# A change to a kernel

A Trainium2 kernel in raw Bass. Each change is traced through the code before it is run; then its result is given, and at the end why.

## The inputs

From the reference program:

~~~python
kernel_name = 'mk_cond_resid_d1_seqx_r2_f8b336'
_drawn_inputs = setup_inputs
def setup_inputs(seed: int=0):
    np.random.seed(seed)
    _w = jnp.asarray
    def _rec_inputs():
        import jax
        import jax.numpy as jnp
        _rk = jax.random.key(seed)
        x = -0.000125 + 0.9999 * jax.random.normal(jax.random.fold_in(_rk, 1), (4, 1024, 1024), jnp.float32)
        _lenS = 1024 - jax.random.randint(jax.random.fold_in(_rk, 7), (4,), 0, max(1, 1024 // 4) + 1, jnp.int32)
        _lenS2 = 1024 - jax.random.randint(jax.random.fold_in(_rk, 8), (4,), 0, max(1, 1024 // 4) + 1, jnp.int32)
        cond_2048 = 7.82532e-05 + 0.0100527 * jax.random.normal(jax.random.fold_in(_rk, 11), (4, 1024), jnp.float32)
        return (x, cond_2048)
    x, cond_2048 = _rec_inputs()
    def _L0_cond_setup():
        import jax, jax.numpy as jnp
        import numpy as np
        NUM_BLOCKS = 8
        NUM_LAYERS = 4
        EPS = 1e-06
        key = jax.random.key(seed)
        ks = jax.random.split(key, 6)
        B, S, H = (4, 2048, 1024)
        inputs = jax.random.normal(ks[0], (B, S, H), dtype=jnp.float32)
        query_vectors = jax.random.normal(ks[1], (NUM_LAYERS, H), dtype=jnp.float32) * 0.01
        lim = float(np.sqrt(6.0 / (H + H)))
        Wk = jax.random.uniform(ks[2], (H, H), minval=-lim, maxval=lim, dtype=jnp.float32)
        Wo = jax.random.uniform(ks[3], (H, H), minval=-lim, maxval=lim, dtype=jnp.float32)
        rms_weight = jnp.ones((H,), dtype=jnp.float32)
        ln_gamma = jnp.ones((H,), dtype=jnp.float32)
        ln_beta = jnp.zeros((H,), dtype=jnp.float32)
        return {'inputs': inputs, 'layer_idx': 1, 'rms_weight': rms_weight, 'query_vectors': query_vectors, 'Wk': Wk, 'Wo': Wo, 'ln_gamma': ln_gamma, 'ln_beta': ln_beta}
    _L0_cond_all = _L0_cond_setup()
    _L0_cond_in = {k: v for k, v in _L0_cond_all.items() if k in ('rms_weight', 'Wk', 'Wo', 'ln_gamma', 'ln_beta')}
    del _L0_cond_all
    return {'x': x, 'cond_2048': cond_2048, 'L0_cond_rms_weight': _L0_cond_in['rms_weight'], 'L0_cond_Wk': _L0_cond_in['Wk'], 'L0_cond_Wo': _L0_cond_in['Wo'], 'L0_cond_ln_gamma': _L0_cond_in['ln_gamma'], 'L0_cond_ln_beta': _L0_cond_in['ln_beta']}
def setup_inputs(seed=0):
    import zlib
    import numpy as np
    out = dict(_drawn_inputs(seed))
    spreads = {'L0_cond_rms_weight': (1.0, 0.6),
     'L0_cond_ln_gamma': (1.0, 0.2),
     'L0_cond_ln_beta': (0.0, 0.1)}
    factors = {}
    for name, (base, spread) in spreads.items():
        noise = np.random.default_rng([zlib.crc32(name.encode()), seed]).standard_normal(out[name].shape)
        drawn = base * np.exp(spread * noise) if base else spread * noise
        out[name] = jnp.asarray(drawn.astype(out[name].dtype))
    for name, factor in factors.items():
        out[name] = (out[name] * factor).astype(out[name].dtype)
    return out
~~~

## The kernel

This version passes the check below. Parts that the changes do not touch are left out, as marked.

~~~python
import concourse.bass as bass
from concourse import mybir
from contextlib import ExitStack
F32 = mybir.dt.float32
BF16 = mybir.dt.bfloat16
ALU = mybir.AluOpType
ACT = mybir.ActivationFunctionType
AX = mybir.AxisListType
LAYER = 1
NUM_BLOCKS = 8
EPS = 1e-6
def kernel_body(
    nc: bass.Bass,
    x: bass.AP,
    cond: bass.AP,
    rms_weight: bass.AP,
    Wk: bass.AP,
    Wo: bass.AP,
    gamma: bass.AP,
    beta: bass.AP,
    out: bass.AP,
):
    B, S, H = x.shape
    P = 128
    NT = S // P
    HC = H // P
    HALF = H // 2
    QK = H // 4
    G = 4
    NG = NT // G
    KR = 32
    KU = 24
    ROW_M, ROW_ONE, ROW_P = 9, 18, 21
# ... lines 34 to 36 left out
    BLOCKS = [0, 2, 4, 6, 1, 3, 5, 7]
    wk_dram = Wk.rearrange("(k p) h -> p k h", p=P)
    wo_dram = Wo.rearrange("(k p) h -> p k h", p=P)
    with ExitStack() as ctx:
        def sb(name, shape, dt=F32):
            return ctx.enter_context(nc.sbuf_tensor(name, shape, dt))
        def pb(name, shape, dt=F32):
            return ctx.enter_context(nc.psum_tensor(name, shape, dt))
        def sem(name):
            return ctx.enter_context(nc.semaphore(name))
        X = sb("X", [P, B * NT * H])
        WkT = sb("WkT", [P, HC, H])
        WoT = sb("WoT", [P, HC, H])
        Pb = sb("Pb", [P, 2 * H])
        x2 = sb("x2", [P, 2, H])
        K3 = 3 * KR
        ROWS = sb("ROWS", [P, 2 * H], BF16)
        RA = ROWS[KR:2 * KR, 0:H]
        C_AT = (0, 2 * KR)
        rT = sb("rT", [P, HC, 32])
        RB = sb("RB", [P, HALF])
        LT = sb("LT", [K3, G * P], BF16)
        identF = sb("identF", [P, P])
        identB = sb("identB", [P, P], BF16)
        MC = sb("MC", [P, HC, KR], BF16)
# ... lines 62 to 68 left out
        GB = sb("GB", [P, 2, HC])
# ... lines 70 to 78 left out
        negmu = sb("negmu", [P, B * NT])
        sqs = sb("sqs", [P, B * NT])
        r0 = sb("r0", [P, B * NT])
        var = sb("var", [P, G])
        nt1 = sb("nt1", [P, G])
        nt2 = sb("nt2", [P, G])
        RM = sb("RM", [P, G, 2])
        RMd = sb("RMd", [P, G, 2])
        SM = sb("SM", [P, G, KR], BF16)
# ... lines 88 to 94 left out
        psC = pb("psC", [P, H])
        psB = pb("psB", [P, H])
        ps6 = pb("ps6", [P, HALF])
# ... lines 98 to 119 left out
        rt_copied = sem("rt_copied")
        k_done = sem("k_done")
        v_done = sem("v_done")
# ... lines 123 to 136 left out
        p_ready = sem("p_ready")
        nmu_step = sem("nmu_step")
        rowsum_done = sem("rowsum_done")
        x2_done = sem("x2_done")
        sq_done = sem("sq_done")
        r0_step = sem("r0_step")
        stat_step = sem("stat_step")
        lt_psum = sem("lt_psum")
        lt_ready = sem("lt_ready")
        a_ready = sem("a_ready")
        c_ready = sem("c_ready")
        mult_done = sem("mult_done")
        final_done = sem("final_done")
        N_CONST = 2
        ROW_STEPS = 20
        STAT_STEPS = 9
        BASE = {c: 7 * (c - 2) for c in range(1, B)}
        block = ctx.enter_context(nc.Block())
        def x_tile(b, j, lo=0, n=H):
            return X[:, bass.ds((b * NT + j) * H + lo, n)]
        @block.sync
        def _(sp):
            def stage(b):
                return X[:, b * NT * H:(b + 1) * NT * H].rearrange("p (n h) -> p n h", h=H)
            def load_x(b, f):
                n = slice(f * NT // 2, (f + 1) * NT // 2)
                sp.dma_start(stage(b)[:, n, :], x_dram[b][:, n, :]).then_inc(x_landed[b][f], 16)
            load_x(0, 0)
            for at, src in ((0, gamma), (HC, beta)):
                sp.dma_start(x2[at:at + HC, 0, 0:P], src.rearrange("(c p) -> c p", p=P)).then_inc(small_landed, 16)
            for at, src in ((0, cond[LAYER, :]), (QK, rms_weight)):
                sp.dma_start(x2[0:4, 1, at:at + QK], src.rearrange("(q k) -> q k", q=4)).then_inc(small_landed, 16)
            load_x(0, 1)
            for dram, at, landed in ((wk_dram, 2, wk_landed), (wo_dram, 3, wo_landed)):
                for m in range(4):
                    k0 = BLOCKS[2 * m]
                    sp.dma_start(stage(at)[:, k0:k0 + 3:2, :], dram[:, k0:k0 + 3:2, :]).then_inc(landed[m], 16)
            load_x(1, 0)
            load_x(1, 1)
            sp.wait_ge(w_psum, 2 * HC)
            load_x(2, 0)
            load_x(2, 1)
            sp.wait_ge(w_psum, 4 * HC)
            load_x(3, 0)
            load_x(3, 1)
            with sp.Fori(0, B * NT // 2 - 1) as i:
                sp.wait_ge(final_done, 2 * i + 2)
                sp.dma_start(out_dram[:, bass.ds(2 * i, 2), :],
                             X[:, bass.ds(2 * i * H, 2 * H)].rearrange("p (n h) -> p n h", h=H)).then_inc(stored, 16)
            for t in range(B * NT - 2, B * NT):
                sp.wait_ge(final_done, t + 1)
                sp.dma_start(out_dram[:, t, :], X[:, t * H:(t + 1) * H]).then_inc(stored, 16)
            sp.wait_ge(stored, 16 * (B * NT // 2 + 1))
        @block.gpsimd
        def _(pool):
            pool.memset(ones[:, :], 0.0).then_inc(const_step, 1)
            pool.wait_ge(const_step, 1)
            pool.memset(ones[:, 3:4], 1.0).then_inc(ones_ready, 1)
            pool.memset(ROWS[0:K3, :], 0.0).then_inc(rows_zeroed, 1)
            pool.memset(identF[:, :], 0.0).then_inc(const_step, 1)
            pool.memset(fold[:, :], 0.0).then_inc(const_step, 1)
            pool.memset(qmask[:, :], 1.0).then_inc(const_step, 1)
            pool.memset(eps_col[:, :], EPS).then_inc(consts_done, 1)
            pool.memset(quad, 1.0).then_inc(const_step, 1)
            pool.wait_ge(const_step, 5)
            pool.affine_select(out=identF[:, :], in_=identF[:, :], compare_op=ALU.not_equal, fill=1.0,
                               base=0, pattern=[[-1, P]], channel_multiplier=1).then_inc(const_step, 1)
            pool.affine_select(out=qmask[:, :], in_=qmask[:, :], compare_op=ALU.is_ge, fill=0.0,
                               base=0, pattern=[[-32, 4]], channel_multiplier=1).then_inc(const_step, 1)
            pool.affine_select(out=quad, in_=quad, compare_op=ALU.is_ge, fill=0.0,
                               base=0, pattern=[[1, P]], channel_multiplier=-32).then_inc(const_step, 1)
            pool.wait_ge(const_step, 8)
            pool.affine_select(out=qmask[:, :], in_=qmask[:, :], compare_op=ALU.is_ge, fill=0.0,
                               base=31, pattern=[[32, 4]], channel_multiplier=-1).then_inc(const_step, 1)
            pool.affine_select(out=quad, in_=quad, compare_op=ALU.is_ge, fill=0.0,
                               base=31, pattern=[[-1, P]], channel_multiplier=32).then_inc(const_step, 1)
            for q in range(4):
                if q:
                    pool.wait_ge(const_step, 10 + q)
                pool.affine_select(out=fold[:, :], in_=fold[:, :], compare_op=ALU.not_equal, fill=1.0,
                                   base=-32 * q, pattern=[[-1, 32]], channel_multiplier=1).then_inc(const_step, 1)
            pool.wait_ge(const_step, 14)
            pool.memset(fence[:, :], 0.0).then_inc(consts_done, 1)
            def add_p(b):
                for j in range(NT):
                    if not (isinstance(b, int) and b == 0 and j < 2):
                        pool.wait_ge(sq_done, b * NT + j - 1)
                    pool.tensor_tensor(x2[:, j % 2, :], x_tile(b, j), Pb[:, bass.ds((b % 2) * H, H)],
                                       ALU.add).then_inc(x2_done, 1)
            pool.wait_ge(p_ready, 1)
            add_p(0)
            with pool.Fori(1, B) as b:
                pool.wait_ge(p_ready, b + 1)
                add_p(b)
        @block.scalar
        def _(act):
            act.preload_act_table_set("natural_log_exp_and_others")
            def rowsum(b, j):
                if j % (NT // 2) == 0:
                    act.wait_ge(x_landed[b][j // (NT // 2)], 16)
                if b or j:
                    act.wait_ge(rowsum_done, b * NT + j)
                act.activation(rowjunk[:, :], x_tile(b, j), ACT.Copy, scale=-1.0 / H,
                               accum_out=negx[:, bass.ds(b * NT + j, 1)]).then_inc(rowsum_done, 1)
            def r_copy(b):
                act.wait_ge(r_summed, b + 1)
                if b:
                    act.wait_ge(rt_psum, b)
                act.activation(RB[:, :], psB[:, 0:HALF], ACT.Copy).then_inc(r_copied, 1)
            def v_copy(b):
                act.wait_ge(v_done, b + 1)
                act.activation(Pb[:, bass.ds((b % 2) * H + HALF, QK)], psB[:, HALF:HALF + QK],
                               ACT.Copy).then_inc(v_copied, 1)
            def kk_sum(b):
                act.wait_ge(k_done, b + 1)
                if b >= 2:
                    act.wait_ge(x2_done, (b - 1) * NT)
                act.activation(Pb[:, bass.ds((b % 2) * H, QK)], psB[:, 0:QK], ACT.Square,
                               accum_out=st[:, 1:2]).then_inc(kk_summed, 1)
            def key_rms(b):
                act.wait_ge(row_step, ROW_STEPS * b + 2)
                act.activation(sc[1], sc[0], ACT.Ln).then_inc(row_act, 1)
                act.wait_ge(row_act, 4 * b + 1)
                act.activation(sc[2], sc[1], ACT.Exp, scale=-0.5).then_inc(row_act, 1)
            def softmax_exp(b):
                act.wait_ge(row_step, ROW_STEPS * b + 8)
                act.activation(sc[6], sc[5], ACT.Exp, accum_out=sc[7][:, 0:1]).then_inc(row_act, 2)
            def p_copy(b):
                act.wait_ge(pb_psum, 2 * (b + 1))
                act.wait_ge(pt_psum, b + 1)
                act.activation(Pb[:, bass.ds((b % 2) * H, H)], (psB if b else psA)[:, :], ACT.Copy,
                               accum_out=sumP[:, 0:1]).then_inc(p_ready, 1)
            def neg_mu(b):
                act.wait_ge(p_ready, b + 1)
                act.activation(sumP[:, 1:2], sumP[:, 0:1], ACT.Copy, scale=-1.0 / H).then_inc(nmu_step, 1)
                act.wait_ge(nmu_step, 2 * b + 1)
                act.wait_ge(rowsum_done, (b + 1) * NT)
                act.activation(negmu[:, bass.ds(b * NT, NT)], negx[:, bass.ds(b * NT, NT)], ACT.Identity,
                               bias=sumP[:, 1:2]).then_inc(nmu_step, 1)
                act.wait_ge(nmu_step, 2 * b + 2)
            def square(b, j):
                act.wait_ge(x2_done, b * NT + j + 1)
                act.activation(x2[:, j % 2, :], x2[:, j % 2, :], ACT.Square,
                               bias=negmu[:, bass.ds(b * NT + j, 1)],
                               accum_out=sqs[:, bass.ds(b * NT + j, 1)]).then_inc(sq_done, 1)
            def first_rstd(b, g):
                at = bass.ds(b * NT + g * G, G)
                act.wait_ge(sq_done, b * NT + (g + 1) * G)
                act.activation(r0[:, at], sqs[:, at], ACT.Ln, scale=1.0 / H, bias=eps_col[:, :]).then_inc(r0_step, 1)
                act.wait_ge(r0_step, 2 * (NG * b + g) + 1)
                act.activation(r0[:, at], r0[:, at], ACT.Exp, scale=-0.5).then_inc(r0_step, 1)
            def w_copy(m):
                WT = WkT if m < HC else WoT
                k = BLOCKS[m % HC]
                for h in range(2):
                    act.wait_ge(w_psum, 2 * m + h + 1)
                    act.activation(WT[:, 4 * h:4 * h + 4, k * P:(k + 1) * P],
                                   psA[:, h * HALF:(h + 1) * HALF].rearrange("p (c k) -> p c k", c=4),
                                   ACT.Copy).then_inc(w_act, 1)
            for j in range(NT // 2 + 1):
                rowsum(0, j)
            r_copy(0)
            for m in range(0, 2 * HC, 2):
                w_copy(m)
                if m < 6:
                    rowsum(0, NT // 2 + 1 + m // 2)
                if m == HC:
                    kk_sum(0)
                if m == HC + 4:
                    act.wait_ge(consts_done, N_CONST)
                    key_rms(0)
            softmax_exp(0)
            v_copy(0)
            p_copy(0)
            rowsum(1, 0)
            rowsum(1, 1)
            for t in range(B * NT):
                b, j = divmod(t, NT)
                if j == 0:
                    neg_mu(b)
                square(b, j)
                if j % G == G - 1:
                    first_rstd(b, j // G)
                for c in range(1, B):
                    k = t - BASE[c]
                    if k == 6 or (c == 1 and t == 0):
                        r_copy(c)
                    if k == 10:
                        kk_sum(c)
                    if k == 12:
                        v_copy(c)
                        key_rms(c)
                    if k == 13:
                        softmax_exp(c)
                    if k == 14:
                        p_copy(c)
                if t + NT + 2 < B * NT:
                    rowsum((t + NT + 2) // NT, (t + 2) % NT)
        @block.vector
        def _(dve):
            steps = [0]
            def const(ins):
                ins.then_inc(dconst, 1)
                steps[0] += 1
                dve.wait_ge(dconst, steps[0])
# ... lines 342 to 347 left out
            const(dve.memset(LT[:, :], 0.0))
            dve.memset(SM[:, :, ROW_ONE:ROW_ONE + 3], 1.0).then_inc(dconst, 1)
            steps[0] += 1
            dve.wait_ge(small_landed, 64)
            dve.tensor_tensor(x2[0:4, 1, 0:QK], x2[0:4, 1, 0:QK], x2[0:4, 1, QK:2 * QK], ALU.mult).then_inc(v_row, 1)
            dve.wait_ge(gb_psum, 1)
            const(dve.tensor_copy(GB[:, :, :], ps6[:, 0:2 * HC].rearrange("p (v c) -> p v c", v=2)))
# ... lines 355 to 358 left out
            const(dve.tensor_tensor(gbp[:, 2, :, :], pp[:, :, :], gbp[:, 1, :, :], ALU.subtract))
            def part_rows(v, at, reps):
                return (MC[:, :, at:at + 3 * reps].rearrange("p c (i j) -> p c i j", j=3),
                        gbp[:, :, v, :].rearrange("p j c -> p c j").unsqueeze(2).broadcast_to([P, HC, reps, 3]))
# ... lines 363 to 366 left out
            def a_rows():
                dve.wait_ge(ra_psum, 1)
                const(dve.tensor_copy(RA, ps7[KR:2 * KR, :]))
                o, i = part_rows(0, ROW_M, 3)
                const(dve.tensor_copy(o, i))
                o, i = part_rows(1, ROW_ONE, 1)
                const(dve.tensor_copy(o, i))
            def rt_copy(b):
                dve.wait_ge(rt_psum, b + 1)
                src = psB[:, HALF:H].rearrange("p (c f u i) -> p c f u i", f=2, u=2, i=32)
                for f in range(2):
                    dst = rT[:, 4 * f:4 * f + 4, :].rearrange("p c (u i) -> p c u i", u=2)
                    dve.tensor_copy(dst, src[:, :, f, :, 0:16]).then_inc(rt_copied, 1)
            def score(b):
                dve.wait_ge(kk_summed, b + 1)
                dve.scalar_tensor_tensor(out=psB[:, 0:QK], in0=psB[:, 0:QK],
                                         scalar=1.0, in1=vv[:, :], op0=ALU.mult, op1=ALU.mult,
                                         accum_out=st[:, 0:1]).then_inc(kv_scored, 1)
            def row_ops(b):
                return lambda ins: ins.then_inc(row_step, 1), lambda n: dve.wait_ge(row_step, ROW_STEPS * b + n)
            def view8(ap):
                return ap.rearrange("o (u i) -> o u i", u=2)
            def row_a(b):
                done, after = row_ops(b)
                dve.wait_ge(rows_psum, b + 1)
                done(dve.tensor_copy(row, psum_rows))
                after(1)
                ss = row[:, 32:64].rearrange("o (u i) -> o u i", u=2)[:, :, 0:4]
                done(dve.tensor_scalar(view8(sc[0]), ss, 1.0 / H, EPS, ALU.mult, ALU.add))
            def row_b(b):
                done, after = row_ops(b)
                s = row[:, 0:32].rearrange("o (u i) -> o u i", u=2)[:, :, 0:4]
                dve.wait_ge(row_act, 4 * b + 2)
                done(dve.scalar_tensor_tensor(out=sc[3], in0=sc[0], scalar=-0.5, in1=sc[2],
                                              op0=ALU.mult, op1=ALU.mult))
                after(3)
                done(dve.tensor_tensor(sc[4], sc[3], sc[2], ALU.mult))
                after(4)
                done(dve.scalar_tensor_tensor(out=sc[1], in0=sc[4], scalar=1.5, in1=sc[2],
                                              op0=ALU.add, op1=ALU.mult))
                after(5)
                done(dve.tensor_tensor(view8(sc[3]), s, view8(sc[1]), ALU.mult))
                after(6)
                done(dve.reduce_max(sc[4][:, 0:1], sc[3], AX.X))
                after(7)
                done(dve.tensor_scalar(sc[5], sc[3], sc[4][:, 0:1], None, ALU.subtract))
            def row_c(b):
                done, after = row_ops(b)
                dve.wait_ge(row_act, 4 * b + 4)
                done(dve.reciprocal(sc[7][:, 1:2], sc[7][:, 0:1]))
                after(9)
                dst = arow.rearrange("o (q u i) -> o q u i", q=4, u=2)[:, :, :, 0:4]
                src = view8(sc[6]).unsqueeze(1).broadcast_to([1, 4, 2, 4])
                done(dve.tensor_scalar(dst, src, sc[7][:, 1:2], None, ALU.mult))
            def col_a(b):
                done, after = row_ops(b)
                dve.wait_ge(acol_psum, b + 1)
                done(dve.tensor_copy(attn[:, :], psum_attn))
                done(dve.tensor_tensor(acol[:, :], qmask[:, :], psum_attn[:, 0:4], ALU.mult))
            def col_b(b):
                done, after = row_ops(b)
                dve.wait_ge(pt_psum, b + 1)
                pt = psum_pt.rearrange("p (s q) -> p q s", s=2)
                kc = lambda ap: ap.rearrange("p (q s) -> p q s", s=2)
                done(dve.tensor_copy(kc(pp[:, 0, :]), pt))
                done(dve.tensor_tensor(kc(pp[:, 1, :]), pt, kc(GB[:, 0, :]), ALU.mult))
                after(14)
                done(dve.tensor_copy(ppp[:, 0, :, :], pp[:, :, :]))
                after(15)
                done(dve.tensor_tensor(pd[:, :, :], pp[:, :, :], ppp[:, 0, :, :], ALU.subtract))
                after(16)
                done(dve.tensor_copy(ppp[:, 1, :, :], pd[:, :, :]))
                after(17)
                done(dve.tensor_tensor(ppp[:, 2, :, :], pd[:, :, :], ppp[:, 1, :, :], ALU.subtract))
                after(18)
                part = lambda v: ppp[:, :, v, :].rearrange("p j c -> p c j")
                done(dve.tensor_copy(MC[:, :, ROW_P:ROW_P + 3], part(0)))
                done(dve.tensor_copy(MC[:, :, 0:9].rearrange("p c (i j) -> p c i j", j=3),
                                     part(1).unsqueeze(2).broadcast_to([P, HC, 3, 3])))
            def rc_copy(b, t=None):
                dve.wait_ge(rc_psum, b + 1)
                if t is not None:
                    dve.wait_ge(c_ready, t + 1)
                c = C_AT[b % 2]
                dve.tensor_copy(ROWS[c:c + KR, H:2 * H], ps7[c:c + KR, :]).then_inc(rc_ready, 1)
            def stats(b, g):
                gi = NG * b + g
                at = bass.ds(b * NT + g * G, G)
                done = lambda ins: ins.then_inc(stat_step, 1)
                after = lambda n: dve.wait_ge(stat_step, STAT_STEPS * gi + n)
                dve.wait_ge(r0_step, 2 * (gi + 1))
                done(dve.tensor_scalar(var[:, :], sqs[:, at], 1.0 / H, EPS, ALU.mult, ALU.add))
                after(1)
                done(dve.scalar_tensor_tensor(out=nt1[:, :], in0=var[:, :], scalar=-0.5, in1=r0[:, at],
                                              op0=ALU.mult, op1=ALU.mult))
                after(2)
                done(dve.tensor_tensor(nt2[:, :], nt1[:, :], r0[:, at], ALU.mult))
                after(3)
                done(dve.scalar_tensor_tensor(out=RM[:, :, 0], in0=nt2[:, :], scalar=1.5, in1=r0[:, at],
                                              op0=ALU.add, op1=ALU.mult))
                after(4)
                done(dve.tensor_tensor(RM[:, :, 1], RM[:, :, 0], negmu[:, at], ALU.mult))
                after(5)
                part = lambda i: SM[:, :, 0:18].rearrange("p t (v i j) -> p t v i j", i=3, j=3)[:, :, :, i, :]
                rep = lambda ap: ap.unsqueeze(3).broadcast_to([P, G, 2, 3])
                done(dve.tensor_copy(part(0), rep(RM[:, :, :])))
                after(6)
                done(dve.tensor_tensor(RMd[:, :, :], RM[:, :, :], part(0)[:, :, :, 0], ALU.subtract))
                after(7)
                done(dve.tensor_copy(part(1), rep(RMd[:, :, :])))
                after(8)
                done(dve.tensor_tensor(part(2), rep(RMd[:, :, :]), part(1), ALU.subtract))
            def lt_copy(b, g):
                dve.wait_ge(lt_psum, NG * b + g + 1)
                if b or g:
                    dve.wait_ge(c_ready, b * NT + g * G)
                if b % 2 == 0:
                    if b and g == 0:
                        dve.memset(LT[2 * KR:K3, :], 0.0)
                    dve.tensor_copy(LT[0:2 * KR, :], ps6h[0:2 * KR, 0:G * P]).then_inc(lt_ready, 1)
                else:
                    if g == 0:
                        dve.memset(LT[0:KR, :], 0.0)
                    dve.tensor_copy(LT[KR:2 * KR, :], ps6h[KR:2 * KR, 0:G * P])
                    dve.tensor_copy(LT[2 * KR:K3, :], ps6h[2 * KR:K3, 0:G * P]).then_inc(lt_ready, 1)
            def mult(b, j):
                dve.wait_ge(a_ready, b * NT + j + 1)
                dve.tensor_tensor(x_tile(b, j), x_tile(b, j), psA[:, :], ALU.mult).then_inc(mult_done, 1)
            def add(b, j):
                dve.wait_ge(c_ready, b * NT + j + 1)
                dve.wait_ge(mult_done, b * NT + j + 1)
                dve.tensor_tensor(x_tile(b, j), x_tile(b, j), psC[:, :], ALU.add).then_inc(final_done, 1)
            def w_copy(m):
                WT = WkT if m < HC else WoT
                k = BLOCKS[m % HC]
                for h in range(2):
                    dve.wait_ge(w_psum, 2 * m + h + 1)
                    dve.tensor_copy(WT[:, 4 * h:4 * h + 4, k * P:(k + 1) * P],
                                    psC[:, h * HALF:(h + 1) * HALF].rearrange("p (c k) -> p c k", c=4)).then_inc(w_dve, 1)
            rt_copy(0)
            for m in range(1, 2 * HC, 2):
                w_copy(m)
                if m == 1:
                    a_rows()
                if m == HC + 1:
                    score(0)
                if m == HC + 3:
                    row_a(0)
                if m == HC + 5:
                    row_b(0)
            row_c(0)
            col_a(0)
            col_b(0)
            rc_copy(0)
            rt_copy(1)
            score(1)
            row_a(1)
            stats(0, 0)
            lt_copy(0, 0)
            for t in range(B * NT):
                b, j = divmod(t, NT)
                if t % G == G - 1 and t + 1 < B * NT:
                    stats(*divmod((t + 1) // G, NG))
                mult(b, j)
                if t % G == G - 1 and t + 1 < B * NT:
                    lt_copy(*divmod((t + 1) // G, NG))
                for c in range(1, B):
                    k = t - BASE[c]
                    if k == 3:
                        rt_copy(c)
                    if k == 5:
                        score(c)
                    if k == 6:
                        row_a(c)
                    if k == 7:
                        row_b(c)
                    if k == 8:
                        row_c(c)
                    if k == 12:
                        rc_copy(c, t)
                add(b, j)
                for c in range(1, B):
                    k = t - BASE[c]
                    if k == 8:
                        col_a(c)
                    if k == 10:
                        col_b(c)
        @block.tensor
        def _(pe):
            mm = nc.tensor.matmul
            def sums(b, half):
                pe.wait_ge(x_landed[b][half], 16)
                for i in range(half * NT // 4, (half + 1) * NT // 4):
                    for f in range(2):
                        for u in range(2):
                            q = 2 * f + u
                            at = (b * NT + 2 * i + u) * H + f * HALF
                            last = mm(psB[32 * q:32 * q + 32, 0:HALF], ones[:, 3 - i:35 - i],
                                      X[:, at:at + HALF], start=(i == 0), stop=(i == NT // 2 - 1))
                if half:
                    last.then_inc(r_summed, 1)
            def sums_t(b):
                pe.wait_ge(r_copied, b + 1)
                if b >= 2:
                    pe.wait_ge(p_ready, b)
                for c in range(4):
                    last = nc.tensor.transpose(psB[:, HALF + c * P:HALF + (c + 1) * P],
                                               RB[:, c * P:(c + 1) * P], identF[:, :])
                last.then_inc(rt_psum, 1)
            def times_w(at, WT, sub, n, done=None):
                for c in range(HC):
                    for q in range(4):
                        k = q * QK + sub * P
                        last = mm(psB[32 * q:32 * q + 32, at + sub * P:at + sub * P + n], rT[:, c, :],
                                  WT[:, c, k:k + n], start=(c == 0), stop=(c == HC - 1))
                if done is not None:
                    last.then_inc(done, 1)
            def keys(b, sub):
                pe.wait_ge(rt_copied, 2 * (b + 1))
                times_w(0, WkT, sub, P, k_done if sub else None)
            def values(b, sub):
                times_w(HALF, WoT, sub, P, v_done if sub else None)
            def rows(b):
                pe.wait_ge(kv_scored, b + 1)
                pe.wait_ge(kk_summed, b + 1)
                if b:
                    pe.wait_ge(rc_ready, b)
                mm(psum_rows[:, 0:32], st[:, 0:1], fold[:, :], start=True, stop=True)
                mm(psum_rows[:, 32:64], st[:, 1:2], fold[:, :], start=True, stop=True).then_inc(rows_psum, 1)
            def attn_col(b):
                pe.wait_ge(row_step, ROW_STEPS * b + 10)
                mm(psum_attn, arow, orow, start=True, stop=True).then_inc(acol_psum, 1)
            def p_rows(b):
                pe.wait_ge(row_step, ROW_STEPS * b + 12)
                pe.wait_ge(v_copied, b + 1)
                if b and b + 1 < B:
                    pe.wait_ge(r_copied, b + 2)
                at = (b % 2) * H + HALF
                for q in (0, 2, 1, 3):
                    if q == 1:
                        pe.wait_ge(p_halves, 2 * (b + 1))
                    mm((psB if b else psA)[:, q * QK:(q + 1) * QK], attn[32 * q:32 * q + 32, :],
                       Pb[32 * q:32 * q + 32, at:at + QK], start=True, stop=True).then_inc(
                        pb_psum if q % 2 else p_halves, 1)
                for s in range(2):
                    last = mm(psum_pt[:, 4 * s:4 * s + 4], Pb[:, at + s * P:at + (s + 1) * P], acol[:, :],
                              start=True, stop=True)
                last.then_inc(pt_psum, 1)
            def part_rows(lo, done):
                for c in range(HC):
                    last = nc.tensor.transpose(ps7[lo:lo + KR, c * P:(c + 1) * P], MC[:, c, :], identB[:, :])
                last.then_inc(done, 1)
            def c_rows(b):
                pe.wait_ge(row_step, ROW_STEPS * (b + 1))
                part_rows(C_AT[b % 2], rc_psum)
            def stat_rows(b, g):
                gi = NG * b + g
                pe.wait_ge(stat_step, STAT_STEPS * (gi + 1))
                for t in range(G):
                    for lo in (KR, C_AT[b % 2]):
                        last = nc.tensor.transpose(ps6h[lo:lo + KR, t * P:(t + 1) * P], SM[:, t, :], identB[:, :])
                last.then_inc(lt_psum, 1)
            def outer(b, j, ps, at, ready, freed):
                t = b * NT + j
                pe.wait_ge(lt_ready, NG * b + j // G + 1)
                if t:
                    pe.wait_ge(freed, t)
                for f in range(2):
                    last = mm(ps[:, f * HALF:(f + 1) * HALF], LT[:, (j % G) * P:(j % G + 1) * P],
                              ROWS[0:K3, at + f * HALF:at + (f + 1) * HALF], start=True, stop=True)
                last.then_inc(ready, 1)
            def a_tile(b, j):
                outer(b, j, psA, 0, a_ready, mult_done)
            def c_tile(b, j):
                outer(b, j, psC, H, c_ready, final_done)
            def w_block(m):
                stage, landed = (2, wk_landed) if m < HC else (3, wo_landed)
                k = BLOCKS[m % HC]
                if m % 2 == 0:
                    pe.wait_ge(landed[m % HC // 2], 16)
                ps, freed = (psA, w_act) if m % 2 == 0 else (psC, w_dve)
                for h in range(2):
                    if m >= 2:
                        pe.wait_ge(freed, 2 * (m // 2 - 1) + h + 1)
                    for c in range(4 * h, 4 * h + 4):
                        at = (stage * NT + k) * H + c * P
                        last = nc.tensor.transpose(ps[:, c * P:(c + 1) * P], X[:, at:at + P], identF[:, :])
                    last.then_inc(w_psum, 1)
            def w_copied(m):
                pe.wait_ge(w_act, m)
                pe.wait_ge(w_dve, m)
            pe.wait_ge(rows_zeroed, 1)
            for _ in range(14):
                mm(ps6[:, :], ROWS[0:K3, 0:P], ROWS[0:K3, 0:HALF], start=True, stop=True)
            pe.wait_ge(ones_ready, 1)
            sums(0, 0)
            pe.wait_ge(consts_done, N_CONST)
            pe.wait_ge(small_landed, 64)
            nc.tensor.transpose(ps6[:, 0:2 * HC], x2[0:2 * HC, 0, 0:P], identF[0:2 * HC, 0:2 * HC])
            pe.wait_ge(v_row, 1)
            mm(ps6[:, QK:2 * QK], quad, x2[0:4, 1, 0:QK], start=True, stop=True).then_inc(gb_psum, 1)
            sums(0, 1)
            sums_t(0)
            w_block(0)
            w_block(1)
            pe.wait_ge(ma_ready, 1)
            part_rows(KR, ra_psum)
            w_block(2)
            w_block(3)
            w_copied(4)
            keys(0, 0)
            for m in range(4, HC):
                w_block(m)
            w_copied(HC)
            keys(0, 1)
            for m in range(HC, HC + 4):
                w_block(m)
            rows(0)
            w_block(HC + 4)
            w_block(HC + 5)
            values(0, 0)
            w_block(HC + 6)
            w_block(HC + 7)
            attn_col(0)
            w_copied(2 * HC)
            values(0, 1)
            p_rows(0)
            c_rows(0)
            sums(1, 0)
            sums(1, 1)
            sums_t(1)
            keys(1, 0)
            keys(1, 1)
            values(1, 0)
            rows(1)
            values(1, 1)
            stat_rows(0, 0)
            for t in range(B * NT):
                b, j = divmod(t, NT)
                a_tile(b, j)
                for c in range(1, B):
                    if t - BASE[c] == 3:
                        sums_t(c)
                    if t - BASE[c] == 12:
                        c_rows(c)
                c_tile(b, j)
                if t % G == G - 1 and t + 1 < B * NT:
                    stat_rows(*divmod((t + 1) // G, NG))
                for c in range(1, B):
                    k = t - BASE[c]
                    if k == 3:
                        keys(c, 0)
                    if k == 4:
                        keys(c, 1)
                    if k == 5:
                        values(c, 0)
                        rows(c)
                    if k == 6:
                        values(c, 1)
                    if k == 8:
                        attn_col(c)
                    if k in (7, 8) and c + 1 < B:
                        sums(c + 1, k - 7)
                    if k == 9:
                        p_rows(c)
_INS = ['x', 'cond_2048', 'L0_cond_rms_weight', 'L0_cond_Wk', 'L0_cond_Wo', 'L0_cond_ln_gamma', 'L0_cond_ln_beta']
def kernel(**inputs):
# ... lines 734 to 738 left out
    for name in _INS:
        a = _np.ascontiguousarray(inputs[name])
        arrays[f"in_{name}_dram"] = a
        args.append(nc.dram_tensor(f"in_{name}_dram", a.shape, mybir.dt.from_np(a.dtype), kind="ExternalInput").ap())
    x = inputs['x']
    args.append(nc.dram_tensor("out_0_dram", x.shape, F32, kind="ExternalOutput").ap())
# ... lines 745 to 748 left out
~~~

## The check

Each version is built for the chip and then run in the instruction-level simulator with its race detector on. The run must end, and the outputs must be finite and agree with the reference within bounds. A version can fail by a data race, a semaphore race, a deadlock, NaN or inf, wrong values, a read of memory that it has not written, or a refusal by the build. The simulator fills memory that was never written with NaN and refuses most reads of bytes that still belong to an earlier tile.

## Change 1, to the kernel above

~~~diff
--- before.py
+++ after.py
@@ -149,8 +149,9 @@
         final_done = sem("final_done")
         N_CONST = 2
         ROW_STEPS = 20
-        STAT_STEPS = 9
-        BASE = {c: 7 * (c - 2) for c in range(1, B)}
+        STAT_STEPS = 10
+        BASE = {2: -2, 3: 6}
+        R_AT, KK_AT, V_AT, EXP_AT, P_AT = {2: 6, 3: 12}, {1: 1, 2: 9, 3: 17}, {1: 2, 2: 10, 3: 18}, {1: 3, 2: 11, 3: 19}, {1: 4, 2: 13, 3: 21}
         block = ctx.enter_context(nc.Block())
         def x_tile(b, j, lo=0, n=H):
             return X[:, bass.ds((b * NT + j) * H + lo, n)]
@@ -217,17 +218,49 @@
                                    base=-32 * q, pattern=[[-1, 32]], channel_multiplier=1).then_inc(const_step, 1)
             pool.wait_ge(const_step, 14)
             pool.memset(fence[:, :], 0.0).then_inc(consts_done, 1)
-            def add_p(b):
-                for j in range(NT):
-                    if not (isinstance(b, int) and b == 0 and j < 2):
-                        pool.wait_ge(sq_done, b * NT + j - 1)
-                    pool.tensor_tensor(x2[:, j % 2, :], x_tile(b, j), Pb[:, bass.ds((b % 2) * H, H)],
-                                       ALU.add).then_inc(x2_done, 1)
-            pool.wait_ge(p_ready, 1)
-            add_p(0)
-            with pool.Fori(1, B) as b:
-                pool.wait_ge(p_ready, b + 1)
-                add_p(b)
+            def add_p(t):
+                if t >= 2:
+                    pool.wait_ge(sq_done, t - 1)
+                pool.tensor_tensor(x2[:, t % 2, :], X[:, t * H:(t + 1) * H],
+                                   Pb[:, (t // NT % 2) * H:(t // NT % 2 + 1) * H], ALU.add).then_inc(x2_done, 1)
+            def stats(g):
+                at = slice(g * G, (g + 1) * G)
+                done = lambda ins: ins.then_inc(stat_step, 1)
+                after = lambda n: pool.wait_ge(stat_step, STAT_STEPS * g + n)
+                pool.wait_ge(r0_step, 2 * (g + 1))
+                if g:
+                    after(0)
+                done(pool.tensor_scalar(var[:, :], sqs[:, at], 1.0 / H, EPS, ALU.mult, ALU.add))
+                after(1)
+                done(pool.tensor_tensor(nt1[:, :], var[:, :], r0[:, at], ALU.mult))
+                after(2)
+                done(pool.tensor_tensor(nt2[:, :], nt1[:, :], r0[:, at], ALU.mult))
+                after(3)
+                done(pool.tensor_scalar(nt1[:, :], nt2[:, :], -0.5, 1.5, ALU.mult, ALU.add))
+                after(4)
+                done(pool.tensor_tensor(RM[:, :, 0], nt1[:, :], r0[:, at], ALU.mult))
+                after(5)
+                done(pool.tensor_tensor(RM[:, :, 1], RM[:, :, 0], negmu[:, at], ALU.mult))
+                after(6)
+                if g:
+                    pool.wait_ge(lt_psum, g)
+                part = lambda i: SM[:, :, 0:18].rearrange("p t (v i j) -> p t v i j", i=3, j=3)[:, :, :, i, :]
+                rep = lambda ap: ap.unsqueeze(3).broadcast_to([P, G, 2, 3])
+                done(pool.tensor_copy(part(0), rep(RM[:, :, :])))
+                after(7)
+                done(pool.tensor_tensor(RMd[:, :, :], RM[:, :, :], part(0)[:, :, :, 0], ALU.subtract))
+                after(8)
+                done(pool.tensor_copy(part(1), rep(RMd[:, :, :])))
+                after(9)
+                done(pool.tensor_tensor(part(2), rep(RMd[:, :, :]), part(1), ALU.subtract))
+            for t in range(B * NT):
+                if t % NT == 0:
+                    pool.wait_ge(p_ready, t // NT + 1)
+                add_p(t)
+                if t == G - 1 or t > G and t % NT == G:
+                    stats(NG * (t // NT))
+                if t % NT == NT - 1:
+                    stats(NG * (t // NT) + 1)
         @block.scalar
         def _(act):
             act.preload_act_table_set("natural_log_exp_and_others")
@@ -300,35 +333,37 @@
                 w_copy(m)
                 if m < 6:
                     rowsum(0, NT // 2 + 1 + m // 2)
-                if m == HC:
+                if m == HC + 2:
                     kk_sum(0)
                 if m == HC + 4:
                     act.wait_ge(consts_done, N_CONST)
                     key_rms(0)
-            softmax_exp(0)
+                    softmax_exp(0)
             v_copy(0)
             p_copy(0)
+            neg_mu(0)
             rowsum(1, 0)
-            rowsum(1, 1)
+            r_copy(1)
             for t in range(B * NT):
                 b, j = divmod(t, NT)
-                if j == 0:
+                if t == 1:
+                    rowsum(1, 1)
+                if t and j == 0:
                     neg_mu(b)
                 square(b, j)
                 if j % G == G - 1:
                     first_rstd(b, j // G)
                 for c in range(1, B):
-                    k = t - BASE[c]
-                    if k == 6 or (c == 1 and t == 0):
+                    if t == R_AT.get(c):
                         r_copy(c)
-                    if k == 10:
+                    if t == KK_AT[c]:
                         kk_sum(c)
-                    if k == 12:
+                    if t == V_AT[c]:
+                        key_rms(c)
+                    if t == EXP_AT[c]:
+                        softmax_exp(c)
                         v_copy(c)
-                        key_rms(c)
-                    if k == 13:
-                        softmax_exp(c)
-                    if k == 14:
+                    if t == P_AT[c]:
                         p_copy(c)
                 if t + NT + 2 < B * NT:
                     rowsum((t + NT + 2) // NT, (t + 2) % NT)
@@ -449,33 +484,6 @@
                     dve.wait_ge(c_ready, t + 1)
                 c = C_AT[b % 2]
                 dve.tensor_copy(ROWS[c:c + KR, H:2 * H], ps7[c:c + KR, :]).then_inc(rc_ready, 1)
-            def stats(b, g):
-                gi = NG * b + g
-                at = bass.ds(b * NT + g * G, G)
-                done = lambda ins: ins.then_inc(stat_step, 1)
-                after = lambda n: dve.wait_ge(stat_step, STAT_STEPS * gi + n)
-                dve.wait_ge(r0_step, 2 * (gi + 1))
-                done(dve.tensor_scalar(var[:, :], sqs[:, at], 1.0 / H, EPS, ALU.mult, ALU.add))
-                after(1)
-                done(dve.scalar_tensor_tensor(out=nt1[:, :], in0=var[:, :], scalar=-0.5, in1=r0[:, at],
-                                              op0=ALU.mult, op1=ALU.mult))
-                after(2)
-                done(dve.tensor_tensor(nt2[:, :], nt1[:, :], r0[:, at], ALU.mult))
-                after(3)
-                done(dve.scalar_tensor_tensor(out=RM[:, :, 0], in0=nt2[:, :], scalar=1.5, in1=r0[:, at],
-                                              op0=ALU.add, op1=ALU.mult))
-                after(4)
-                done(dve.tensor_tensor(RM[:, :, 1], RM[:, :, 0], negmu[:, at], ALU.mult))
-                after(5)
-                part = lambda i: SM[:, :, 0:18].rearrange("p t (v i j) -> p t v i j", i=3, j=3)[:, :, :, i, :]
-                rep = lambda ap: ap.unsqueeze(3).broadcast_to([P, G, 2, 3])
-                done(dve.tensor_copy(part(0), rep(RM[:, :, :])))
-                after(6)
-                done(dve.tensor_tensor(RMd[:, :, :], RM[:, :, :], part(0)[:, :, :, 0], ALU.subtract))
-                after(7)
-                done(dve.tensor_copy(part(1), rep(RMd[:, :, :])))
-                after(8)
-                done(dve.tensor_tensor(part(2), rep(RMd[:, :, :]), part(1), ALU.subtract))
             def lt_copy(b, g):
                 dve.wait_ge(lt_psum, NG * b + g + 1)
                 if b or g:
@@ -508,53 +516,58 @@
                 w_copy(m)
                 if m == 1:
                     a_rows()
-                if m == HC + 1:
+                if m == HC + 3:
                     score(0)
-                if m == HC + 3:
+                if m == HC + 5:
                     row_a(0)
-                if m == HC + 5:
                     row_b(0)
-            row_c(0)
+                    row_c(0)
             col_a(0)
             col_b(0)
             rc_copy(0)
             rt_copy(1)
             score(1)
             row_a(1)
-            stats(0, 0)
+            row_b(1)
+            row_c(1)
+            col_a(1)
             lt_copy(0, 0)
             for t in range(B * NT):
                 b, j = divmod(t, NT)
-                if t % G == G - 1 and t + 1 < B * NT:
-                    stats(*divmod((t + 1) // G, NG))
                 mult(b, j)
                 if t % G == G - 1 and t + 1 < B * NT:
                     lt_copy(*divmod((t + 1) // G, NG))
-                for c in range(1, B):
+                for c in range(2, B):
                     k = t - BASE[c]
                     if k == 3:
                         rt_copy(c)
-                    if k == 5:
+                    if k == 6:
                         score(c)
-                    if k == 6:
+                    if k == 7:
                         row_a(c)
-                    if k == 7:
-                        row_b(c)
                     if k == 8:
                         row_c(c)
                     if k == 12:
                         rc_copy(c, t)
+                if t == 2:
+                    rc_copy(1, t)
                 add(b, j)
-                for c in range(1, B):
+                for c in range(2, B):
                     k = t - BASE[c]
+                    if k == 7:
+                        row_b(c)
                     if k == 8:
                         col_a(c)
                     if k == 10:
                         col_b(c)
+                if t == 0:
+                    col_b(1)
         @block.tensor
         def _(pe):
             mm = nc.tensor.matmul
             def sums(b, half):
+                if b == 2 and half == 0:
+                    pe.wait_ge(p_ready, 2)
                 pe.wait_ge(x_landed[b][half], 16)
                 for i in range(half * NT // 4, (half + 1) * NT // 4):
                     for f in range(2):
@@ -573,19 +586,19 @@
                     last = nc.tensor.transpose(psB[:, HALF + c * P:HALF + (c + 1) * P],
                                                RB[:, c * P:(c + 1) * P], identF[:, :])
                 last.then_inc(rt_psum, 1)
-            def times_w(at, WT, sub, n, done=None):
-                for c in range(HC):
+            def times_w(at, WT, lo, n, chunks, done):
+                for c in chunks:
                     for q in range(4):
-                        k = q * QK + sub * P
-                        last = mm(psB[32 * q:32 * q + 32, at + sub * P:at + sub * P + n], rT[:, c, :],
+                        k = q * QK + lo
+                        last = mm(psB[32 * q:32 * q + 32, at + lo:at + lo + n], rT[:, c, :],
                                   WT[:, c, k:k + n], start=(c == 0), stop=(c == HC - 1))
-                if done is not None:
+                if done is not None and HC - 1 in chunks:
                     last.then_inc(done, 1)
-            def keys(b, sub):
+            def keys(b, part):
                 pe.wait_ge(rt_copied, 2 * (b + 1))
-                times_w(0, WkT, sub, P, k_done if sub else None)
-            def values(b, sub):
-                times_w(HALF, WoT, sub, P, v_done if sub else None)
+                times_w(0, WkT, 0, QK, range(2 * part, 2 * part + 2), k_done)
+            def values(b, part):
+                times_w(HALF, WoT, 0, QK, range(2 * part, 2 * part + 2), v_done)
             def rows(b):
                 pe.wait_ge(kv_scored, b + 1)
                 pe.wait_ge(kk_summed, b + 1)
@@ -599,7 +612,7 @@
             def p_rows(b):
                 pe.wait_ge(row_step, ROW_STEPS * b + 12)
                 pe.wait_ge(v_copied, b + 1)
-                if b and b + 1 < B:
+                if b > 1 and b + 1 < B:
                     pe.wait_ge(r_copied, b + 2)
                 at = (b % 2) * H + HALF
                 for q in (0, 2, 1, 3):
@@ -655,9 +668,11 @@
             def w_copied(m):
                 pe.wait_ge(w_act, m)
                 pe.wait_ge(w_dve, m)
+            def warm(n):
+                for _ in range(n):
+                    mm(psC[:, 0:HALF], ROWS[0:K3, 0:P], ROWS[0:K3, 0:HALF], start=True, stop=True)
             pe.wait_ge(rows_zeroed, 1)
-            for _ in range(14):
-                mm(ps6[:, :], ROWS[0:K3, 0:P], ROWS[0:K3, 0:HALF], start=True, stop=True)
+            warm(14)
             pe.wait_ge(ones_ready, 1)
             sums(0, 0)
             pe.wait_ge(consts_done, N_CONST)
@@ -665,64 +680,84 @@
             nc.tensor.transpose(ps6[:, 0:2 * HC], x2[0:2 * HC, 0, 0:P], identF[0:2 * HC, 0:2 * HC])
             pe.wait_ge(v_row, 1)
             mm(ps6[:, QK:2 * QK], quad, x2[0:4, 1, 0:QK], start=True, stop=True).then_inc(gb_psum, 1)
+            warm(8)
             sums(0, 1)
             sums_t(0)
             w_block(0)
             w_block(1)
             pe.wait_ge(ma_ready, 1)
             part_rows(KR, ra_psum)
-            w_block(2)
-            w_block(3)
+            for m in range(2, 6):
+                w_block(m)
             w_copied(4)
-            keys(0, 0)
-            for m in range(4, HC):
+            pe.wait_ge(rt_copied, 2)
+            times_w(0, WkT, 0, P, range(HC), None)
+            for m in range(6, HC + 2):
                 w_block(m)
             w_copied(HC)
-            keys(0, 1)
-            for m in range(HC, HC + 4):
+            times_w(0, WkT, P, P, range(HC), k_done)
+            for m in range(HC + 2, HC + 6):
                 w_block(m)
             rows(0)
-            w_block(HC + 4)
-            w_block(HC + 5)
-            values(0, 0)
+            w_copied(HC + 4)
+            times_w(HALF, WoT, 0, P, range(HC), None)
             w_block(HC + 6)
             w_block(HC + 7)
             attn_col(0)
+            sums(1, 0)
             w_copied(2 * HC)
-            values(0, 1)
+            times_w(HALF, WoT, P, P, range(HC), v_done)
             p_rows(0)
+            sums(1, 1)
             c_rows(0)
-            sums(1, 0)
-            sums(1, 1)
             sums_t(1)
-            keys(1, 0)
-            keys(1, 1)
+            for part in range(4):
+                keys(1, part)
             values(1, 0)
+            values(1, 1)
             rows(1)
-            values(1, 1)
+            values(1, 2)
+            values(1, 3)
+            attn_col(1)
+            p_rows(1)
             stat_rows(0, 0)
             for t in range(B * NT):
                 b, j = divmod(t, NT)
                 a_tile(b, j)
-                for c in range(1, B):
-                    if t - BASE[c] == 3:
+                if t == 0:
+                    sums(2, 0)
+                if t == 2:
+                    c_rows(1)
+                for c in range(2, B):
+                    k = t - BASE[c]
+                    if k == 3:
                         sums_t(c)
-                    if t - BASE[c] == 12:
+                    if k == 4:
+                        keys(c, 0)
+                    if k == 5:
+                        keys(c, 2)
+                    if k == 6:
+                        values(c, 0)
+                    if k == 7:
+                        values(c, 2)
+                    if k == 12:
                         c_rows(c)
                 c_tile(b, j)
+                if t == 0:
+                    sums(2, 1)
                 if t % G == G - 1 and t + 1 < B * NT:
                     stat_rows(*divmod((t + 1) // G, NG))
-                for c in range(1, B):
+                for c in range(2, B):
                     k = t - BASE[c]
-                    if k == 3:
-                        keys(c, 0)
                     if k == 4:
                         keys(c, 1)
                     if k == 5:
-                        values(c, 0)
+                        keys(c, 3)
+                    if k == 6:
                         rows(c)
-                    if k == 6:
                         values(c, 1)
+                    if k == 7:
+                        values(c, 3)
                     if k == 8:
                         attn_col(c)
                     if k in (7, 8) and c + 1 < B:
~~~

### Trace

1. Hunks in order.
- Constants: `STAT_STEPS` 9 to 10; `BASE = {2: -2, 3: 6}`; new tables `R_AT`, `KK_AT`, `V_AT`, `EXP_AT`, `P_AT`.
- Pool: the `Fori` is unrolled; `stats(g)` moves here from the vector queue, touching `var, nt1, nt2, RM, RMd, SM`, `stat_step`, with waits on `r0_step`, `lt_psum`.
- Scalar: `kk_sum(0)` moves to m=10; `softmax_exp(0)` goes inside m=12; `neg_mu(0)` and `r_copy(1)` go before the loop; the schedule becomes table driven.
- Vector: stats removed; `row_b(1)`, `row_c(1)`, `col_a(1)` precede the loop, `col_b(1)` follows add 0, `rc_copy(1,2)` sits at t=2.
- Tensor: `sums(2,0)` waits `p_ready` 2; `times_w` takes chunks; `p_rows` changes its `r_copied` guard; `warm` writes psC; new order for sums, keys, values.

2. Pool operands. Stats uses `tensor_scalar`, `tensor_tensor`, `tensor_copy` on SBUF tensors only, so the no-PSUM rule for GpSimd holds. The arithmetic: nt1=var·r0, nt2=var·r0², nt1=1.5−0.5·nt2, RM0=nt1·r0. This equals the old Newton step. Done calls: var, nt1, nt2, nt1, RM0, RM1, part0, RMd, part1, part2 = 10, matching `STAT_STEPS`. Rewriting nt1 at step 4 follows `after(3)`, so its reader is complete.

3. Is `stats(g)` called for g=0..7 in order? t=3: `t == G - 1`, stats(0). t=7: stats(1). t=12 (t>4, 12%8==4): stats(2). t=15: stats(3). t=20: stats(4), 23: 5, 28: 6, 31: 7. t=4: `t > G` is false. All eight, in order. SM reuse waits `lt_psum >= g`, so stat_rows g−1 has finished reading.

4. Does Pool deadlock with scalar? stats(0) after add_p(3) waits `r0_step` 2, from first_rstd after square 3, needing x2_done 4: issued. Square 4 needs add_p(4), after stats(0), which needs only r0. Fine. stats(1) at t=7 waits r0_step 4 and `lt_psum` 1: stat_rows(0) after the prologue on tensor. stats(2) after add_p(12) needs lt_psum 2: stat_rows(1) at t=3 on tensor. add_p(8) waits p_ready 2, from p_copy(1) at t=4 on scalar. negmu is read in stats(0): written before square.

5. add_p slots: t%2, waits sq_done t−1 so square t−2 is complete. t=0,1 have no wait. Who last used x2? gamma rows and v_row, read by the tensor queue before gb_psum; p_ready(1) follows much later on that queue. Closed. The x tile read in add_p and then multiplied: the vector mult(t) writes X after a_ready, which needs lt_ready, lt_psum, stat_step of the group, r0 of squares, x2_done. Closed. Pb: p_copy(b) writes the Pb half b%2; kk_sum(b>=2) waits x2_done (b−1)·8. For b=2: 8. add_p(7) done.

6. Scalar order. kk_sum(2) at t=9 needs x2_done 8: done by square 7. It needs k_done 3?: `k_done >= b+1` =3. Increments: HC−1=7 lies only in range(6,8), part 3, so keys(c,3) increments once; batch 0 once by the explicit call. Values likewise via part 3. Right.

7. Prologue of tensor versus scalar and vector. Block 0: w_blocks 2..5, `w_copied(4)`, keys sub 0, blocks 6..9, w_copied(8), keys sub 1 with k_done. Scalar's kk_sum(0) is after w_copy(10). Block 10's transposes are issued after k_done, w_psum fine. Block 11 on vector then score(0), needing kk_summed 1. Tensor: blocks 10..13 need freed: block 12 needs w_act 2·5+h+1 up to 12: w_copy(10) issued before kk_sum. Good. Block 13 needs w_dve for m=11: before score. Good. rows(0) waits kv_scored, kk_summed. Scalar w_copy(12) then key_rms waits row_step 2: row_a(0) after vector w_copy(13), rows_psum. Fine. softmax_exp waits row_step 8: row_b. row_c waits row_act 4. Then vector w_copy(15). Tensor after rows(0): w_copied(12), w_act 12 where w_act counts two per block: m=0..10 give 12; the threshold matches blocks 0..11. Wo k-blocks copied: m=8..11, BLOCKS 0,2,4,6. `times_w(HALF,...,0,P)` uses k=q·256, blocks 0,2,4,6. Good. For keys sub 0: w_copied(4): blocks 0..3. Good. Blocks 14, 15: block 14 is freed by w_act 14, which is block 12, before key_rms; block 15 by w_dve 14, which is block 13, before row_a(0). Good; attn_col(0) needs row_step 10 from row_c(0). Good.

8. `sums(1,0)` now runs before v_copy of batch 0. It writes psB[:,0:HALF], the k region read by kk_sum(0) and score(0), both complete through rows(0). r_copy(0) is complete through rt_psum. values(0) write the other half, bank 1 of psB. However sums(1,0) opens a group in bank 0 alone and nothing else touches that bank until sums(1,1): p_rows(0) writes psA and psum_pt, whose location is left out (lines 98 to 119). The old sequence had sums(1,*) after p_rows; attn_col, p_rows and c_rows now sit between the halves. If psum_attn, psum_pt were in psB bank 0 they would hurt; in the old code, p_rows(1) ran with psB rewritten wholesale while psum_pt was needed, so psum_pt is not in psB. psum_rows likewise is live with psB k/v. x_landed[1][0]: loaded after the weights, no dependence on w_psum. Fine.

9. sums_t(1) writes psB[HALF:]: v region (512..767) read by v_copy(0). p_rows(0) waited v_copied 1. rt_copy(1) on vector is after rc_copy(0). sums_t waits r_copied 2: r_copy(1) on scalar follows neg_mu(0), rowsum(1,0). neg_mu(0) needs p_ready 1, rowsum_done 8. rowsum count for batch 0: j=0..4 plus m=0,2,4 gives 5,6,7: 8. r_copy(1) needs r_summed 2 from sums(1,1), after p_rows(0). No cycle. c_rows(0) before sums_t waits row_step 20, by col_b(0). Fine.

10. rT WAR: rt_copy(1) overwrites rT after rt_psum 2, which follows values(0) on the in-order tensor queue. Fine. psB bank 1: the vector reads via rt_copy(1) while tensor waits rt_copied 4 in keys. Then keys write bank 0, whose reader r_copy(1) is complete.

11. Chunked accumulation: now keys(1) use n=QK=256 columns at lo=0, c across parts, start at c=0 and stop at c=7. Values: bank 1, HALF+0..256, start at c==0. Four q quadrants are separate. Between parts, rows(1) writes psum_rows, elsewhere. In batches 2,3, between parts come a_tile, c_tile (psA, psC). OK. RB-derived transposes in bank 1 precede values; the zero region only clears bits.
Is psB bank 0 quadrant-wise accessed by scalar while tensor writes bank 1? Different banks.

12. Scalar and vector for batch 1. kk_sum(1) at t=1 on scalar, after square(1). score(1) in the vector prologue waits kk_summed 2. row_a(1) waits rows_psum 2. Tensor: rows(1) waits kv_scored. Scalar reaches t=1: square(0), square(1) need x2_done 2, p_ready 1 only. kk_sum(1): k_done 2. Then t=2: key_rms(1) waits row_step 22, row_a(1). t=3: square(3), first_rstd(0), softmax_exp(1) row_step 28, v_copy(1) v_done 2: values(1,3) after rows(1). p_copy(1) at t=4 waits pb_psum 4, pt_psum 2: p_rows(1) on tensor in the prologue, waits row_step 32, v_copied 2. col_a(1) increments 31 and 32: row steps per batch: row_a 2, row_b 6 (8), row_c 2 (10)? row_c: reciprocal=9, tensor_scalar=10, col_a 11,12, col_b 8 = 20. In row_c `done` twice. Good. So square(4) at t=4 precedes p_copy(1): needs add_p(4), after stats(0), r0_step 2 from t=3 first_rstd. Fine, no tensor dependence.
Vector lt_copy(0,0) then waits lt_psum 1: stat_rows(0,0), stat_step 10 from Pool. Fine.

13. p_rows(1) writes psB wholly: bank 0 (q 0,1) and bank 1. `b > 1` guard drops the r_copied 3 wait. Readers of psB: kk_sum(1), score(1) done through rows; v_copy(1) awaited; the q loop order 0,2 then wait p_halves, 1,3. Bank 1 q=2 overwrites columns 512..767, v, copied. Fine. Then sums(2,0) writes bank 0 and waits p_ready 2, p_copy(1) having read it. p_copy(1) at scalar t=4; tensor at t=0 blocks between a_tile(0) and c_tile(0). Vector: mult(0), then add(0) waits c_ready 1; col_b(1) after add 0. p_copy needs no col_b. OK. And psum_pt(1) is read by col_b(1) after p_rows(1), fine; does anything overwrite psum_pt sooner? stat_rows(0,0) writes ps6h now after p_rows(1) and before col_b(1). Where do psum_pt, psum_attn and psum_rows lie? Left out. Old: stat_rows(0,0) ran after rows(1), attn_col(1) at t=8+BASE... k=8 → t=1, p_rows(1) k=9 → t=2, then stat_rows at t=3 after p_rows; col_b(1) at k=10 → t=3 after lt_copy(0,1) at t=3. So then also stat_rows(0,1) landed between p_rows(1) and col_b(1); same overlap, disjoint data. Race by bank: stat_rows against vector col_b read of psum_pt in the same bank? In the old code, col_b(1) at t=3 came after lt_copy, which waited lt_psum of that stat_rows. Now col_b(1) at t=0 follows lt_copy(0,0), which waited lt_psum 1. The next stat_rows(0,1) is at t=3 after c_tile(3), waiting freed add(2): after col_b(1). Good. col_a(1) reads psum_attn while tensor is at p_rows waiting row_step 32. Good.

14. Can ps7 hold these? part_rows writes ps7 at c_rows(1), t=2, waiting row_step 40, i.e. col_b(1). Good. rc_copy(1,2) waits rc_psum 2 and c_ready 3; c_tile(2) follows c_rows(1). ROWS rows of c=64 are zero-weighted in LT for batch 0, but a race with c_tile reading would matter: c_tile(3) comes after? It reads ROWS[0:96, H:2H], including rows 64..95 while rc_copy(1) writes? rc_copy precedes add(2), and c_tile(3) waits final_done 3, after rc_copy on vector; same-queue completion: add(2) increments final_done after rc_copy issued earlier in the FIFO. Old form had the same relation, rc_copy(c,t) before add(t). The DVE drain page states the next op does not start until the pipe empties, which orders completion.

15. Batch 2, BASE −2. t=0: sums(2,0), sums(2,1) after c_tile(0). x_landed[2]: loads wait w_psum 16 — stage 2 slots Wk. fine. t=1 (k=3): sums_t(2) after a_tile(1): r_copied 3, p_ready 2. r_copy(2) at R_AT t=6 on scalar! Waits r_summed 3 (t=0 tensor) . Tensor blocks at t=1 until scalar reaches t=6. Squares 5,6 need add_p up to 6; Pool after stats(0) runs without tensor: waits sq_done only. Good. Scalar first_rstd(0,0) earlier. Rowsum t+10 up to 16 at t=6: rowsum(2,0) x_landed. Fine. So no cycle.
rt_copy(2) vector at t=1 before add(1). keys(2,0) at t=2 (k=4) waits rt_copied 6. rc_copy(1,2) at t=2 on vector is after rt_copy(2). Vector t=1 rt_copy waits rt_psum 3: tensor sums_t(2) before c_tile(1). Good.
score(2) at k=6, t=4, before add(4): needs kk_summed 3: scalar t=9, kk_sum(2), waiting k_done 3 (keys(2,3) after c_tile(3), t=3), x2_done 8. Scalar at t=8: neg_mu(1) p_ready 2, rowsum_done 16: rowsums issued through t+10: at t=5 gives 15. square(8), (9) need add_p(8,9), after stats(1) on Pool at t=7: r0_step 4 and `lt_psum` 1 — done in the prologue. Good. stats(1) done; then stat_rows(1) at tensor t=3, stat_step 20, needs scalar t=7. Fine. And add_p(10) needs sq_done 9.

16. rows(2) at t=4 after c_tile(4) needs kv_scored 3 (vector, before add(4)) and rc_ready 2 (t=2). row_a(2) k=7, t=5 before add(5), rows_psum 3. Then row_b after add(5): needs row_act 4·2+2=10, key_rms(2) scalar t=10 needing row_step 42. square(10): add_p(10). Good. row_c k=8, t=6: row_act 12, softmax_exp at scalar t=11, row_step 48 from row_b. v_copy(2) at t=11: v_done 3, values(2,3) after c_tile(5). first_rstd(2) at t=11. attn_col(2) at t=6 after c_tile(6); p_rows(2) k=9, t=7: row_step 52 (col_a(2) after add(6)), v_copied 3, r_copied 4: r_copy(3) at scalar t=12. r_summed 4: sums(3,0),(3,1) at k=7,8, t=5 and 6.

17. But sums(3,0) at tensor t=5 writes psB bank 0 while batch 2 is in progress: readers kk_sum(2), score(2) complete by rows(2). Old code did it at k 7,8 too. r_copy(3) waits rt_psum 3. p_rows(2) bank 0 write waits r_copied. Scalar t=12: square(12) needs add_p(12), Pool p_ready 2. stats(2) after add_p(12) waits lt_psum 2: tensor t=3. Good. p_copy(2) at t=13 needs p_rows(2) at tensor t=7. square(13): Pool add_p(13) after stats(2), r0_step 6 by scalar t=11. Good. stat_rows(2) at t=7: tensor, stat_step 30, before p_rows(2). lt_copy(1,0) at vector t=7. Vector at t=7 does mult(7), lt_copy waits lt_psum 3 and c_ready 8. Good. add(7) was reached after lt_copy; tensor c_tile(7) needs final_done 7. Fine. col_b(2) k=10, t=8.
Pool t=15 stats(3): lt_psum 3. t=16 p_ready 3.

18. Is p_copy(2) Pb writing safe? p_copy(2) writes Pb[0], last read on Pool by add_p(7) and on tensor by p_rows(2), whose pb_psum and pt_psum it waits for. st accum: kk_sum(2) writes st[:,1] at t=9 after rows(1) read: k_done 3 follows rows(1) in the queue. sumP: p_copy(1) at t=4 overwrites after neg_mu(0) done. sc: key_rms(2) after row_step. sc buffers fine. p_copy(2)'s accum sumP after neg_mu(1) at t=8.

19. Batch 3, BASE 6. sums_t(3) k=3, t=9: r_copied 4, p_ready 3. rt_copy t=9. score t=12: kk_sum(3) at scalar t=17: x2_done 16, k_done 4 at tensor t=11. Scalar t=16 neg_mu(2): p_ready 3. rowsum 24 fine. square(16,17): Pool after stats(3), lt_psum 3 at tensor t=7. Good. Rows at t=12; row_a t=13; row_b after add(13) needs scalar t=18; softmax t=19; first_rstd(4). p_rows(3) t=15, p_copy(3) t=21. stats(4) on Pool after add_p(20): lt_psum 4 (tensor t=11, stat_rows(3), stat_step 40 Pool t=15). square(21) is behind stats(4). Good. p_rows(3) col_a after add(14). stat_rows(4) t=15 before p_rows(3). col_b(3) t=16, c_rows(3) t=18, rc_copy(3,18), used from t=24. c_rows(2): k=12, t=10, rc_copy(2,10), used from 16. rc_copy(2) writes ROWS[0:32] during batch 1; rows of batch 0 zeroed by memset LT[0:32] at g==0. OK. ROWS other column half untouched.

20. Semaphore races: multi-engine increments? `stat_step` Pool only. row_act by scalar only. The row_step wait 4*b+1 on key_rms: softmax increments by 2, total 4. `rowsum` waits `rowsum_done` itself. kk_sum/score: st. `w_act`/psA: p_rows(0) writes psA after w_copied(16).

21. `warm(14)` and `warm(8)` write psC[:,0:HALF] reading ROWS[0:96], including H? reads columns 0:512, zeroed. w_block(1) later writes psC in tensor order. No one reads. ROWS WAR: a_rows vector copy into RA after ra_psum, later than warm on the tensor queue. Does the middle of the vector constants write ROWS or read ps6? ps6 holds gb; warm(8) now avoids it. Previously ps6 was fully written by warm; now ps6 columns 16..255 unwritten; GB copies 0:16, and the hidden lines presumably read QK:2QK. vv writes etc. are unseen. ps6h view of ps6: lt_copy(0,0) reads ps6h[0:64, 0:512], written by stat_rows lo=32 and C_AT(0)=0. lt_copy odd reads rows 32..96, lo=32,64. Covered.

22. Is Pool's column-wise work across cores? All partition-local, with waits. DVE lost stats; waits that left: r0_step in vector ordering. Did vector rely on stats for negmu? No. Tensor reads SM[:, :, 18:21] ones set by dconst memset on vector and columns 21..31 by hidden lines; SM was formerly vector-written, and the tensor waited stat_step from vector. Now Pool writes SM 0:18 while the initial vector memset of SM (ROW_ONE:ROW_ONE+3, and perhaps a whole zero) must precede. Order: dconst chain, then gb_psum-dependent vector work, row steps, p_rows waits row_step 12 from vector → p_ready → Pool. The vector itself waits dconst for all consts, so transitively ordered. The tensor also waited row_step. Closed.

23. sqs, r0 reuse: distinct columns per t. `negx` fine. rowjunk via rowsum_done waits. `final` stores read X by final_done. x_landed visibility for Pool add_p: Pool waits p_ready only, which depends on tensor sums waiting x_landed for that batch; sums(b,1) precedes p_rows(b). Good. rowsum(1,1) at t=1 follows rowsum(1,0), with the wait 9; order 8, 9, then t=0: `rowsum(1, 2)` issued at t=0 in the loop tail, before rowsum(1,1) at t=1! At t=0: t+NT+2=10 → rowsum(1,2), which waits `rowsum_done >= b*NT+j = 10`. Issued so far: 8 for batch 0, plus rowsum(1,0) = 9. rowsum(1,1) is issued only at t==1, behind it on the same scalar queue. So the count stays at 9 and the wait for 10 never passes.

24. Recheck: prologue has `rowsum(1, 0)`, `r_copy(1)`. Loop t=0: `if t == 1` false; square(0); tail `if t + NT + 2 < B * NT: rowsum((0+10)//8=1, (2)%8=2)`. `act.wait_ge(rowsum_done, 8+2)`. Batch 0 rowsums: `for j in range(5)` gives 5; w_copy m=0,2,4 gives j=5,6,7: 8. Total 9. Only scalar's rowsum increments `rowsum_done`. No other printed line increments it. Scalar waits for itself for ever; kk_sum(1) at t=1 never issues, so score(1), rows(1) and every later tile wait as well.

25. Forecast: the reordering elsewhere traces cleanly, including step 8's banks as far as the printed lines show. The hang in steps 23 and 24 is certain on every schedule, met at the first loop trip, before any output can be stored. Deadlock is expected.

Verdict before the run: it deadlocks (chance of passing: 3 in 100).

### Result

The version deadlocked.

~~~text
DeadlockException: Deadlock detected!
simulate(): machine quiescent with 41 timeline(s) still parked — deadlock:
  core 0 I-145: parked on SemWait { wait: SyncWait { sync_type: semaphore, id: 152, ant_name: Some("sq_done"), wait_mode: sem_ge_imm, wait_value: Some(2), wait_reg: None }, receive_overhead_ns: 35 }
  core 0 I-1580: parked on SemWait { wait: SyncWait { sync_type: semaphore, id: 135, ant_name: Some("kv_scored"), wait_mode: sem_ge_imm, wait_value: Some(2), wait_reg: None }, receive_overhead_ns: 12 }
  core 0 I-2198: parked on SemWait { wait: SyncWait { sync_type: semaphore, id: 160, ant_name: Some("final_done"), wait_mode: sem_ge_reg, wait_value: None, wait_reg: Some("SP_tmp_81") }, receive_overhead_ns: 0 }
[cut]
~~~

## Trying a fix

Steps 23 and 24 found this fault. The message fits: Pool's `add_p(3)` wants `sq_done` 2 from `square(1)`, `rows(1)` wants `kv_scored` 2, and the store loop wants `final_done`. The scalar queue's own `rowsum_done` line is not shown; the message is cut.

~~~diff
--- before.py
+++ after.py
@@ -347,5 +347,5 @@
             for t in range(B * NT):
                 b, j = divmod(t, NT)
-                if t == 1:
+                if t == 0:
                     rowsum(1, 1)
                 if t and j == 0:
~~~

`rowsum(1, 1)` now waits for 9 and raises `rowsum_done` to 10 before the tail of trip 0 asks for it, so the counts run in order up to 32. It still follows `r_copy(1)`, as the change intends. No semaphore total or buffer changes. The remaining risk is a race or a bank overlap in the new tensor order that the hang hid, chiefly around left-out PSUM views; the printed waits cover those traced. Chance of passing: 86 in 100.

The patched version passed the check.

The run confirms that `rowsum_done` now reaches 10 before `rowsum(1, 2)` waits for it, and that nothing hidden by the hang fails the check; no chip ran it. The patch cures the fault. It gives up only the placing of `rowsum(1, 1)` behind trip 0: it now precedes `square(0, 0)`. Directly before the tail `rowsum`, under `if t == 0:`, would keep it behind that square. No hunk was tested alone.

## Why change 1 failed

A wait needs its increment from another engine or from earlier on its own queue; the code's `rowsum_done` chain, raised by the scalar queue alone, requires its calls in index order. Before the change, `rowsum(1, 1)` stood before the loop and so ahead of each tail call. The Trainium skill's PSUM page calls ScalarE's queue strict FIFO, so a chip would hang too; not run.

The trace in hindsight. Steps 23 and 24 decided it; the count of 9 against a wait of 10 holds on recount.

Step 12 is false at "Scalar reaches t=1": the queue stops in the tail of t=0, so `kk_sum(1)`, `softmax_exp(1)` and `p_copy(1)` are never issued. Step 15's "So no cycle" for `sums_t(2)` also takes scalar to t=6, which the failing version never reaches; the schedule it describes applies to the patched version. Step 4's "Fine" assumes the same progress: `square(0, 3)` and `first_rstd(0, 0)` are never issued, and `add_p(3)` itself parks. Steps 16 to 19 assume it too. Step 23 corrects all of these in effect.

Four smaller slips did not bear on the verdict. Step 8 says that `attn_col`, `p_rows` and `c_rows` sit between the halves of `sums(1, *)`; in the code `attn_col(0)` comes before `sums(1, 0)` and `c_rows(0)` after `sums(1, 1)`, so only the waits of `w_copied(2 * HC)`, the second `times_w` for the values and `p_rows(0)` lie between them. Step 5 puts `p_ready` on the tensor queue; `p_copy` raises it on the scalar queue, after it waits for the tensor queue's `pt_psum`. Step 14 ends by letting the drain order completion, but the Trainium skill's VectorE page says that the drain is not a data-visibility fence. Step 20 writes `row_step` for the `4 * b + 1` wait in `key_rms`; the code waits there on `row_act`.

Steps 8, 13, 21 and 22 rest partly on left-out lines (places of `psum_pt`, `psum_attn`, constants). The patched version shares that code, so its pass settles those doubts for the simulator, not the chip.

To carry over. When a change moves one call of a chain whose members wait on the chain's own counter, and no other engine raises that counter, list every remaining call on that engine in issue order, including those in the loop's tail, and check that each wait value has already been reached by earlier calls.
